# A change to a kernel

A Trainium2 kernel in raw Bass. Each change is traced through the code before it is run; then its result is given, and at the end why.

## The inputs

From the reference program:

~~~python
kernel_name = 'mk_adaln_d1_jaxref_r8_d2fa8e'
~~~

The reference program's inputs, by name, type and shape:

~~~text
L0_attn_x: float32 [2, 512, 256]
L0_attn_w_qkv: float32 [256, 768]
L0_attn_w_o: float32 [256, 256]
L0_attn_dw1: float32 [256, 1, 4, 128]
L0_attn_qkw: float32 [1, 4, 128, 4, 16]
L0_attn_dd_w: float32 [256, 1, 64]
L0_ffn_router_w: float32 [256, 8]
L0_ffn_gate_w: float32 [8, 256, 256]
L0_ffn_up_w: float32 [8, 256, 256]
L0_ffn_down_w: float32 [8, 256, 256]
L0_ffn_shared_gate_w: float32 [256, 256]
L0_ffn_shared_up_w: float32 [256, 256]
L0_ffn_shared_down_w: float32 [256, 256]
L0_c: float32 [2, 256]
L0_wmod: float32 [256, 1536]
~~~

## The kernel

This version passes the check below. Parts that the changes do not touch are left out, as marked.

~~~python
import concourse.bass as bass
from concourse import mybir
from contextlib import ExitStack, contextmanager
P = 128
F32 = mybir.dt.float32
BF16 = mybir.dt.bfloat16
ALU = mybir.AluOpType
ACT = mybir.ActivationFunctionType
AX = mybir.AxisListType
MASKED = 1e30
class Done:
    def __init__(self, sem):
        self.sem, self.base, self.n = sem, 0, 0
    def mark(self, ins, by=1):
        ins.then_inc(self.sem, by)
        self.n += by
        return self.base + self.n
    def now(self):
        return self.base + self.n
    def enter(self, var, per):
        saved = (self.base, self.n)
        self.base, self.n = self.base + self.n + var * per, 0
        return saved
    def leave(self, saved, times, per):
        assert self.n == per, (self.n, per)
        self.base, self.n = saved[0], saved[1] + times * per
def adaln_layer(nc, x, w_qkv, w_oT, dw1, qkw, dd_w, router_w, gate_w, up_w, down_w,
                shared_gate, shared_up, shared_down, cT, wmod, slots_in, slots_out, out):
    BT, D = x.shape
    B = cT.shape[1]
    T = BT // B
    NT = BT // P
    TI = T // P
    KT = D // P
    C, _, M4 = qkw.shape
    N = M4 // 4
    HD = D // N
    R = 2
    G = N // 4
    E = router_w.shape[1]
    F = gate_w.shape[2]
    NSLOT = slots_in.shape[0] // P
    EW = KT * 2 * F + (F // P) * D
    QSCALE = -float(HD) ** -0.5
    LN_EPS, RMS_EPS = 1e-5, 1e-6
    TRI = [P * (t * (t + 1) // 2) for t in range(TI + 1)]
    TRK = [P * (TI * s - s * (s - 1) // 2) for s in range(TI + 1)]
    assert D == 256 and N == 16 and C == 4 and TI == 4 and F == D and E == 8
    assert NSLOT * P >= BT + E * (P - 1) and NSLOT % 4 == 0
    with ExitStack() as ctx:
        def sb(name, shape, dt=F32):
            return ctx.enter_context(nc.sbuf_tensor(name, shape, dt))
        def sem(name):
            return ctx.enter_context(nc.semaphore(name))
        bank = [ctx.enter_context(nc.psum_tensor(f"bank{i}", [P, 512], F32)) for i in range(8)]
        xs = sb("xs", [P, NT, D])
        mod = sb("mod", [P, B, 6 * D])
        ident = sb("ident", [P, P])
# ... lines 59 to 70 left out
        ddw_s = sb("ddw_s", [P, KT, 64])
# ... lines 72 to 74 left out
        W = sb("W", [P, NT, C * M4])
        DD = sb("DD", [P, NT, 64])
        big = sb("big", [P, E * EW])
        cut = [0]
        def part(*shape):
            n = shape[0] * shape[1]
            cut[0] += n
            return big[:, cut[0] - n:cut[0]].rearrange("p (a b) -> p a b", a=shape[0])
        V = part(NT, D)
        QK = part(NT, 2 * D)
        QT = part(KT, T)
        KTr = part(KT, T)
        QW = part(R * KT, T)
        KW = part(R * KT, T)
        assert cut[0] <= E * EW
        QC = sb("QC", [P, G, T])
        KC = sb("KC", [P, G, T])
        HQ = sb("HQ", [P, R, TRI[TI]])
        HK = sb("HK", [P, R, TRK[TI]])
        Hp = early[:, :].rearrange("p (r n) -> p r n", r=R)
        O = sb("O", [P, TI, D])
        VK = sb("VK", [P, TI, N, 2, HD])
# ... lines 97 to 100 left out
        DG = sb("DG", [P, 2, TI, R, 2, P])
        late4 = sb("late4", [P, 4096])
        Hk = late4[:, 0:R * TRK[TI]].rearrange("p (r n) -> p r n", r=R)
        VW = DG[:, 0, :, :, :, :].rearrange("p s r j c -> p s r (j c)")
        X = sb("X", [P, 4, T])
        Xf = X[:, :, :].rearrange("p a n -> p (a n)")
        XH = [Xf[:, 0:TRI[TI]], late4[:, R * TRK[TI]:R * TRK[TI] + TRI[TI]]]
        Y = sb("Y", [P, 2, T])
        YT = [Y[:, 1, 2 * P:3 * P], Y[:, 1, 0:2 * P], Xf[:, TRI[TI]:TRI[TI] + 3 * P], Y[:, 0, :]]
        hT = sb("hT", [P, 2, KT, P])
        ZT = [Y[:, 1, 3 * P:4 * P], late4[:, R * TRK[TI] + TRI[TI]:], Xf[:, TRI[TI] + 3 * P:TRI[TI] + 6 * P],
              hT[:, :, :, :].rearrange("p a k t -> p (a k t)")]
        PT = sb("PT", [P, 2, T])
# ... lines 114 to 118 left out
        c_rows = [Y[:, i // 2, D + P * (i % 2):D + P * (i % 2) + P] for i in range(KT * B)]
        RD = sb("RD", [P, 2 * TI, P])
        h = Y[:, :, 0:D]
        late = DG[:, 1, :, :, :, :].rearrange("p a b c d -> p (a b c d)")
        gl = late[:, 0:1024].rearrange("p (a n) -> p a n", a=2)
        gh = late[:, 1024:2048].rearrange("p (a c t) -> p a c t", a=2, c=C)
        wmod_s = [QC[:, :, :].rearrange("p a b -> p (a b)")[:, 0:6 * D],
                  KC[:, :, :].rearrange("p a b -> p (a b)")[:, 0:6 * D]]
        stackv = late4
        stack = [stackv[:, 512 * i:512 * i + 512] for i in range(5)]
        sq = DG[:, 0, :, :, :, :].rearrange("p a b c d -> p (a b c d)")[:, 0:1024]
# ... lines 130 to 134 left out
        RING = 4
# ... lines 136 to 144 left out
        before = sb("before", [P, P])
# ... lines 146 to 160 left out
        dve_step, pe_step, pool_step = sem("dve_step"), sem("pe_step"), sem("pool_step")
        pool_ready, ones_ready = sem("pool_ready"), sem("ones_ready")
        c_exp, c_ready, mod_mm, mod_copied = (sem(n) for n in ("c_exp", "c_ready", "mod_mm", "mod_copied"))
        var_ready, root_ready = sem("var_ready"), sem("root_ready")
        h_ready, hT_mm, hT_ready = sem("h_ready"), sem("hT_mm"), sem("hT_ready")
        dwh_mm, g_sq, g_arg, g_tanh, g_ready = (sem(n) for n in ("dwh_mm", "g_sq", "g_arg", "g_tanh", "g_ready"))
        proj_mm, proj_copied = sem("proj_mm"), sem("proj_copied")
        stack_ready, stack_mm, stack_act, stack_dve = (sem(n) for n in ("stack_ready", "stack_mm", "stack_act", "stack_dve"))
        hh_mm, hq_copied, hk_copied = sem("hh_mm"), sem("hq_copied"), sem("hk_copied")
        rows_ready, w2_ready, pair_ready, vw_ready = sem("rows_ready"), sem("w2_ready"), sem("pair_ready"), sem("vw_ready")
        own_read, sums_clear, term_ready, rsum_ready, w1r_ready, rd_ready, hk_added = (
            sem(n) for n in ("own_read", "sums_clear", "term_ready", "rsum_ready", "w1r_ready", "rd_ready", "hk_added"))
        logit_mm, logit_read, prod_ready = sem("logit_mm"), sem("logit_read"), sem("prod_ready")
# ... lines 174 to 183 left out
        C_LOGIT, C_PT, C_HP, C_ONE, C_E, C_X1 = 16, 8, 8, 1, 2, 1
        STEPS = 4 * TI
        T_LAG, C_LAG, V_LAG = 6, 7, 8
        P_LAG = 2
        def at(k):
            return k % TI, k // TI % 4
        @contextmanager
        def counted(done, loop, times, per):
            with loop as var:
                saved = done.enter(var, per)
                yield var
                done.leave(saved, times, per)
        def run_groups(fori, step, lag):
            for k in range(lag):
                step(0, k, False)
            with fori(0, G - 1) as g:
                for k in range(lag, STEPS + lag):
                    step(g, k, False)
            for k in range(lag, STEPS + lag):
                step(G - 1, k, True)
        def bc(ap, axis, n):
            a = ap.unsqueeze(axis)
            shape = list(a.shape)
            shape[axis] = n
            return a.broadcast_to(shape)
        def weight(b, t, c, r, head):
            flat = W[:, :, :].rearrange("p t w -> p (t w)")
            return flat[:, bass.ds(b * (TI * C * M4) + head + (t * C * M4 + c * M4 + r * N), 1)]
        def weights_of(tile):
            return W[:, bass.ds(tile, 1), :].rearrange("p a (c i n) -> p (a c) i n", c=C, i=4)
        def expert_weights(base, e=None):
            if e is None:
                w = base
            else:
                w = base[:, bass.ds(e * EW, EW)]
            return (w[:, 0:2 * KT * F].rearrange("p (k n) -> p k n", k=KT),
                    w[:, 2 * KT * F:EW].rearrange("p (k n) -> p k n", k=F // P))
        LAG = 3
        def run_experts(fori, step):
            for j in range(-NT, LAG):
                step(0, j, False)
            with fori(0, NSLOT // RING - 1) as i:
                for j in range(LAG, RING + LAG):
                    step(i, j, False)
            for j in range(LAG, RING + LAG):
                step(NSLOT // RING - 1, j, True)
        def there(j, last):
            return j >= -NT and (j < RING or not last)
# ... lines 232 to 247 left out
            def load_expert(base, gate, up, down, landed):
                g, d = expert_weights(base)
                sp.dma_start(g[:, :, 0:F], gate.rearrange("(k p) n -> p k n", p=P)).then_inc(landed, 16)
                sp.dma_start(g[:, :, F:2 * F], up.rearrange("(k p) n -> p k n", p=P)).then_inc(landed, 16)
                sp.dma_start(d, down.rearrange("(k p) n -> p k n", p=P)).then_inc(landed, 16)
# ... lines 253 to 269 left out
        def _(pool):
# ... lines 271 to 297 left out
            with pool.Fori(0, B) as b:
# ... lines 299 to 321 left out
                def diagonals(g, p, s):
                    pool.wait_ge(w2_ready, (b * G + g) * 2 + (p + 1))
                    pool.tensor_tensor(DG[:, p, s, :, :, :], bc(bc(ident[:, :], 1, 2), 1, R),
                                       bc(Wk2[:, s, :, 2 * p:2 * p + 2], 3, P), ALU.mult).then_inc(pair_ready, 1)
# ... lines 326 to 332 left out
                pool.memset(Hp[:, :, :], 0.0).then_inc(sums_clear, 1)
                def step(g, k, last):
                    def term(k):
                        t, m = at(k)
                        y = YT[t][:, 0:P * (t + 1)]
                        pool.wait_ge(prod_ready, (b * G + g) * STEPS + (k + 1))
                        pool.sem_inc(pool_step, 1)
                        pool.tensor_tensor(y, y, ZT[t][:, 0:P * (t + 1)], ALU.add).then_inc(term_ready, 1)
                    def prepare(k):
                        gk, p = (g, 1) if k % STEPS < 8 else (g + 1, 0)
                        if p == 1 or not last:
                            if k % 2 == 0:
                                copy_rows(gk, p, k % 8 // 2, (b * G + g) * STEPS + (k + P_LAG + 1))
                            else:
                                diagonals(gk, p, k % 8 // 2)
# ... lines 348 to 351 left out
                run_groups(pool.Fori, step, P_LAG)
                pool.wait_ge(logit_read, (b + 1) * G * STEPS - 8 + C_LOGIT)
                for s in range(TI):
                    for r in range(R):
# ... lines 356 to 359 left out
            for t in range(NT):
                pool.wait_ge(rows_scaled, t + 1)
                pool.indirect_dma_start(out=slots_in[:, :], out_offset=bass.IndirectOffsetOnAxis(ap=row_of[:, t:t + 1], axis=0),
                                        in_=rows[:, t, :], in_offset=None).then_inc(d_scatter, 16)
            pool.wait_ge(d_scatter, 16 * NT)
            for r in range(RING):
                pool.dma_start(slot_x[:, r, :], slots_in[P * r:P * (r + 1), :]).then_inc(d_slot[r], 16)
            with pool.Fori(0, NSLOT // RING - 1) as i:
                for r in range(RING):
                    pool.wait_ge(xT_mm, i * RING + (r + 1))
                    pool.dma_start(slot_x[:, r, :], slots_in[bass.ds(i * (RING * P) + (RING + r) * P, P), :]).then_inc(d_slot[r], 16)
            for r in range(RING):
                pool.wait_ge(d_y[r], 16 * (NSLOT // RING + 1))
            for t in range(NT):
                pool.indirect_dma_start(out=back[:, t, :], out_offset=None, in_=slots_out[:, :],
                                        in_offset=bass.IndirectOffsetOnAxis(ap=row_of[:, t:t + 1], axis=0)).then_inc(d_back[t], 16)
        @block.scalar
        def _(act):
            act.sem_inc(pt_ready, C_E)
            act.sem_inc(hmT_ready, C_E)
            act.sem_inc(xT_ready, C_E)
            act.sem_inc(proj_copied, C_E)
            act.wait_ge(d_c, 16)
            act.activation(c_e[:, 0, :], c_s[:, :], ACT.Exp, scale=-1.0).then_inc(c_exp, 1)
            for i in range(3 * B):
                act.wait_ge(mod_mm, i + 1)
                act.activation(mod[:, i // 3, 512 * (i % 3):512 * (i % 3) + 512], bank[i][:, :], ACT.Copy).then_inc(mod_copied, 1)
            def root(i, n):
                act.wait_ge(var_ready, i + 1)
                act.activation(nw[:, 1, 0:n], nw[:, 0, 0:n], ACT.Sqrt).then_inc(root_ready, 1)
            root(0, NT)
            with act.Fori(0, B) as b:
                for t in range(TI):
                    tile, p = b * TI + t, t % 2
                    bk = bank[4 * p:4 * p + 4]
                    act.wait_ge(hT_mm, tile + 1)
                    act.activation(hT[:, p, :, :], bk[0][:, 0:D].rearrange("p (k t) -> p k t", k=KT), ACT.Copy).then_inc(hT_ready, 1)
                    act.wait_ge(dwh_mm, tile + 1)
                    act.activation(gl[:, p, :], bk[2][:, :], ACT.Square).then_inc(g_sq, 1)
                    act.wait_ge(g_arg, tile + 1)
                    act.activation(gl[:, p, :], gl[:, p, :], ACT.Tanh, scale=0.7978845608028654).then_inc(g_tanh, 1)
                    act.wait_ge(proj_mm, tile + 1)
                    act.activation(QK[:, tile, 0:D], bk[1][:, 0:D], ACT.Copy, scale=QSCALE)
                    act.activation(QK[:, tile, D:2 * D], bk[1][:, D:2 * D], ACT.Copy)
                    act.activation(V[:, tile, :], bk[0][:, D:2 * D], ACT.Copy)
                    act.activation(DD[:, tile, :], bk[3][:, D:D + 64], ACT.Tanh)
                    act.activation(W[:, tile, :], bk[3][:, 0:D], ACT.Copy, scale=0.5).then_inc(proj_copied, 1)
            root(1, 64)
            with act.Fori(0, B) as b:
                for t in range(TI):
                    tile = b * TI + t
                    act.wait_ge(stack_mm, tile * 5 + 1)
                    act.activation(QC[:, :, P * t:P * (t + 1)], bank[0][:, :].rearrange("p (a t) -> p a t", t=P), ACT.Copy).then_inc(stack_act, 1)
                    act.wait_ge(stack_mm, tile * 5 + 3)
                    act.activation(KC[:, :, P * t:P * (t + 1)], bank[2][:, :].rearrange("p (a t) -> p a t", t=P), ACT.Copy).then_inc(stack_act, 1)
                    act.wait_ge(stack_mm, tile * 5 + 5)
                    act.activation(QT[:, :, P * t:P * (t + 1)], bank[4][:, 0:2 * P].rearrange("p (a t) -> p a t", t=P), ACT.Copy)
                    act.activation(KTr[:, :, P * t:P * (t + 1)], bank[4][:, 2 * P:4 * P].rearrange("p (a t) -> p a t", t=P), ACT.Copy).then_inc(stack_act, 1)
                for t in range(TI):
                    for r in range(R):
                        n = 4 * t + 2 * r
                        act.wait_ge(hh_mm, b * 16 + (n + 1))
                        act.activation(HQ[:, r, TRI[t]:TRI[t + 1]], bank[n % 8][:, 0:P * (t + 1)], ACT.Copy).then_inc(hq_copied, 1)
                act.wait_ge(hq_copied, (b + 1) * 8)
                def step(g, k, last):
                    base = (b * G + g) * STEPS
                    def product(k):
                        t, m = at(k)
                        if k % 8 == 0:
                            act.wait_ge(w2_ready, (b * G + g) * 2 + (k // 8 + 1))
                        act.wait_ge(logit_read, base + (k - 3 + C_LOGIT))
                        act.activation(YT[t][:, 0:P * (t + 1)], HQ[:, 0, TRI[t]:TRI[t + 1]], ACT.Copy, scale=Wq2[:, t, 0, m:m + 1])
                        act.activation(ZT[t][:, 0:P * (t + 1)], HQ[:, 1, TRI[t]:TRI[t + 1]], ACT.Copy,
                                       scale=Wq2[:, t, 1, m:m + 1]).then_inc(prod_ready, 1)
                    def exponential(k):
                        t, m = at(k)
                        x = XH[m % 2][:, TRI[t]:TRI[t + 1]]
                        act.wait_ge(logit_read, base + (k + 1 + C_LOGIT))
                        act.activation(x, x, ACT.Exp, bias=rowmin[:, t:t + 1], scale=-1.0,
                                       accum_out=rowsum[:, t:t + 1]).then_inc(exp_done, 1)
                    def diagonal(k):
                        t, m = at(k)
                        act.wait_ge(rsum_ready, base + (k + 1))
                        act.activation(RD[:, m % 2 * TI + t, :], ident[:, :], ACT.Copy, scale=rsum[:, t:t + 1]).then_inc(rd_ready, 1)
                    def transposed(k):
                        s, m = at(k)
                        act.wait_ge(pt_mm, base + (k + 1 + C_PT))
                        act.wait_ge(pv_mm, base + (k - 1 + C_E))
                        act.wait_ge(hk_added, base + (k - 1 + C_HP))
                        act.activation(PT[:, k % 2, 0:P * (TI - s)], bank[4 + k % 2][:, 0:P * (TI - s)], ACT.Copy).then_inc(pt_ready, 1)
                    if k == 0:
                        product(0)
# ... lines 452 to 478 left out
            def step(i, j, last):
                def slot_transposed(j):
                    act.wait_ge(xT_mm, i * RING + (j + 1))
                    act.wait_ge(gu_mm, i * RING + (NT + j - 1))
                    act.activation(slot_xT[:, j % 2, :, :], bank[6 + j % 2][:, 0:D].rearrange("p (k t) -> p k t", k=KT), ACT.Copy).then_inc(xT_ready, 1)
                def tanh(j):
                    act.wait_ge(gu_mm, i * RING + (NT + j + 1))
                    act.wait_ge(hm_ready, i * RING + (NT + j - 1 + C_E))
                    act.activation(Y[:, j % 2, 0:F], bank[j % 2][:, 0:F], ACT.Tanh, scale=0.5).then_inc(th_ready, 1)
                def hidden_transposed(j):
                    act.wait_ge(hmT_mm, i * RING + (NT + j + 1 + C_E))
                    act.wait_ge(dn_mm, i * RING + (NT + j - 1 + C_E))
                    act.activation(hT[:, j % 2, :, :], bank[2 + j % 2][:, 0:F].rearrange("p (k t) -> p k t", k=KT), ACT.Copy).then_inc(hmT_ready, 1)
                if j >= 0 and there(j, last):
                    slot_transposed(j)
# ... lines 494 to 499 left out
        def _(dve):
            done = Done(dve_done)
            def wait(v):
                dve.wait_ge(dve_done, v)
# ... lines 504 to 512 left out
            dve.wait_ge(c_exp, 1)
            wait(done.mark(dve.tensor_scalar(c_e[:, 1, :], c_e[:, 0, :], 1.0, None, ALU.add)))
            wait(done.mark(dve.reciprocal(c_e[:, 2, :], c_e[:, 1, :])))
            wait(done.mark(dve.tensor_tensor(c_e[:, 0, :], c_e[:, 2, :], c_s[:, :], ALU.mult)))
# ... lines 517 to 519 left out
            def layernorm_stats():
                for t in range(NT):
                    v = done.mark(dve.bn_stats(stats[:, t, :], xs[:, t, :]))
                wait(v)
                for t in range(NT):
                    v = done.mark(dve.bn_aggr(mean_var[:, t, :], stats[:, t, :]))
                wait(v)
                dve.tensor_scalar(nw[:, 0, 0:NT], mean_var[:, :, 1], LN_EPS, None, ALU.add).then_inc(var_ready, 1)
            def rsqrt(i, n, r):
                dve.wait_ge(root_ready, i + 1)
                wait(done.mark(dve.reciprocal(r, nw[:, 1, 0:n])))
                wait(done.mark(dve.tensor_tensor(nw[:, 2, 0:n], r, r, ALU.mult)))
                wait(done.mark(dve.tensor_tensor(nw[:, 2, 0:n], nw[:, 2, 0:n], nw[:, 0, 0:n], ALU.mult)))
                wait(done.mark(dve.tensor_scalar(nw[:, 2, 0:n], nw[:, 2, 0:n], -0.5, 1.5, ALU.mult, ALU.add)))
                wait(done.mark(dve.tensor_tensor(r, r, nw[:, 2, 0:n], ALU.mult)))
            dve.wait_ge(d_x, 16)
            layernorm_stats()
            rsqrt(0, NT, rstd[:, :])
            dve.wait_ge(mod_copied, 3 * B)
            for o in (1, 4):
                v = done.mark(dve.tensor_scalar(mod[:, :, o * D:(o + 1) * D], mod[:, :, o * D:(o + 1) * D], 1.0, None, ALU.add))
            for o in (2, 5):
                gate = mod[:, :, o * D:(o + 1) * D]
                up, low = (sq[:, i * B * D:(i + 1) * B * D].rearrange("p (b d) -> p b d", b=B) for i in range(2))
                done.mark(dve.tensor_scalar(up, gate, 0.0, None, ALU.is_ge))
                wait(done.mark(dve.tensor_scalar(low, gate, 0.0, None, ALU.is_lt)))
                done.mark(dve.scalar_tensor_tensor(up, gate, 0.25, up, ALU.max, ALU.mult))
                wait(done.mark(dve.scalar_tensor_tensor(low, gate, -0.25, low, ALU.min, ALU.mult)))
                wait(done.mark(dve.tensor_tensor(gate, up, low, ALU.add)))
            def modulated(dst, tile, b, scale, shift):
                wait(done.mark(dve.tensor_scalar(dst, xs[:, tile, :], mean_var[:, tile, 0:1], rstd[:, bass.ds(tile, 1)], ALU.subtract, ALU.mult)))
                wait(done.mark(dve.tensor_tensor(dst, dst, mod[:, b, scale * D:(scale + 1) * D], ALU.mult)))
                return dve.tensor_tensor(dst, dst, mod[:, b, shift * D:(shift + 1) * D], ALU.add)
            PER = 3 * TI
            with dve.Fori(0, B) as b:
                saved = done.enter(b, PER)
                modulated(h[:, 0, :], b * TI, b, 1, 0).then_inc(h_ready, 1)
                for t in range(TI):
                    tile, p = b * TI + t, t % 2
                    pre = bank[4 * p + 2]
                    if t + 1 < TI:
                        modulated(h[:, 1 - p, :], tile + 1, b, 1, 0).then_inc(h_ready, 1)
                    dve.wait_ge(g_sq, tile + 1)
                    wait(done.mark(dve.tensor_scalar(gl[:, p, :], gl[:, p, :], 0.044715, 1.0, ALU.mult, ALU.add)))
# ... lines 564 to 566 left out
                done.leave(saved, B, PER)
            dve.wait_ge(proj_copied, NT + C_E)
            w1 = W[:, :, :].rearrange("p t (c i n) -> p (t c) (i n)", c=C, i=4)[:, :, 0:2 * N]
            wait(done.mark(dve.tensor_tensor(sq.rearrange("p (a b) -> p a b", b=2 * N), w1, w1, ALU.mult)))
            wait(done.mark(dve.tensor_reduce(nw[:, 0, :], sq.rearrange("p (a b) -> p a b", b=N), AX.X, ALU.add)))
            dve.tensor_scalar(nw[:, 0, :], nw[:, 0, :], 1.0 / N, RMS_EPS, ALU.mult, ALU.add).then_inc(var_ready, 1)
            rsqrt(1, 64, rrms[:, :])
            w1 = W[:, :, :].rearrange("p t (c i n) -> p (t c) i n", c=C, i=4)[:, :, 0:2, :]
            done.mark(dve.tensor_tensor(w1, w1, bc(rrms[:, :].rearrange("p (a i) -> p a i", i=2), 3, N), ALU.mult))
            for o in (0, 2 * N):
                v = done.mark(dve.tensor_scalar(DD[:, :, o:o + N], DD[:, :, o:o + N], 1.0, None, ALU.add))
            wait(v)
            dve.wait_ge(pool_ready, 1)
            PER_B = TI + 2 * G + TI * 2
            with dve.Fori(0, B) as b:
                saved_b = done.enter(b, PER_B)
                for t in range(TI):
                    tile = b * TI + t
                    w = weights_of(tile)
                    q3 = QK[:, tile, 0:D].rearrange("p (n h) -> p n h", n=N)
# ... lines 587 to 615 left out
                def step(g, k, last):
                    base = (b * G + g) * STEPS
                    def logits(k):
                        t, m = at(k)
                        dve.wait_ge(logit_mm, base + (k + 1))
                        dve.wait_ge(term_ready, base + (k + 1))
                        dve.wait_ge(pt_mm, base + (k - 7 + C_PT))
                        dve.wait_ge(hp_added, base + (k - 7 + C_HP))
                        dve.sem_inc(dve_step, 1)
                        dve.tensor_tensor_reduce(out=XH[m % 2][:, TRI[t]:TRI[t + 1]], in0=bank[k % 4][:, 0:P * (t + 1)], in1=YT[t][:, 0:P * (t + 1)],
                                                 scale=1.0, scalar=3e38, op0=ALU.add, op1=ALU.min,
                                                 accum_out=rowmin[:, t:t + 1]).then_inc(logit_read, 1)
                    def sum_inverted(k):
                        t, m = at(k)
                        dve.wait_ge(exp_done, base + (k + 1))
                        dve.reciprocal(rsum[:, t:t + 1], rowsum[:, t:t + 1]).then_inc(rsum_ready, 1)
                    def weights(k):
                        t, m = at(k)
                        dve.wait_ge(rsum_ready, base + (k + 1))
                        dve.wait_ge(hp_added, base + (k - 3 + C_HP))
                        head = g * 4 + (m + k // STEPS * 4)
                        w = W[:, :, :].rearrange("p t w -> p (t w)")[:, bass.ds(b * (TI * C * M4) + head + (t * C * M4 + 2 * M4), 2 * N)]
                        dve.tensor_scalar(w1r[:, t, :], w[:, 0:N + 1:N], rsum[:, t:t + 1], None, ALU.mult).then_inc(w1r_ready, 1)
                    def query_sums(k):
                        t, m = at(k)
                        dve.wait_ge(w1r_ready, base + (k + 1))
                        dve.wait_ge(hp_added, base + (k - 3 + C_HP))
                        for r in range(R):
                            hp = Hp[:, r, TRI[t]:TRI[t + 1]]
                            ins = dve.scalar_tensor_tensor(hp, XH[m % 2][:, TRI[t]:TRI[t + 1]], w1r[:, t, r:r + 1], hp, ALU.mult, ALU.add)
                        ins.then_inc(hp_added, 1)
                    def key_sums(k):
                        s, m = at(k)
                        dve.wait_ge(pt_ready, base + (k + 1 + C_E))
                        dve.wait_ge(hk_added, base + (k - 3 + C_HP))
                        for r in range(R):
                            hk = Hk[:, r, TRK[s]:TRK[s + 1]]
                            ins = dve.scalar_tensor_tensor(hk, PT[:, k % 2, 0:P * (TI - s)], weight(b, s, 3, r, g * 4 + (m + k // STEPS * 4)), hk, ALU.mult, ALU.add)
                        ins.then_inc(hk_added, 1)
                    def own_outputs(p):
                        n0 = g * 4 + 2 * p
                        own = bank[6 + p][:, 0:TI * 4 * HD].rearrange("p (t j u h) -> p t j u h", t=TI, j=2, u=2)
                        o = O[:, :, bass.ds(n0 * HD, 2 * HD)].rearrange("p t (j h) -> p t j h", j=2)
                        dve.wait_ge(pv_mm, base + (8 * p + 8 + C_E))
                        wait(done.mark(dve.tensor_tensor(o, own[:, :, :, 0, :], bc(DD[:, bass.ds(b * TI, TI), bass.ds(n0 + 2 * N, 2)], 3, HD), ALU.mult)))
                        dve.tensor_tensor(o, own[:, :, :, 1, :], o, ALU.add).then_inc(own_read, 1)
                    if k >= 1 and (k - 1 < STEPS or not last):
                        sum_inverted(k - 1)
                    if k < STEPS or not last:
                        logits(k)
                    if k >= 1 and (k - 1 < STEPS or not last):
                        if k == 1:
                            dve.wait_ge(sums_clear, b + 1)
                        weights(k - 1)
                        query_sums(k - 1)
                    if k >= V_LAG:
                        if k - V_LAG < STEPS or not last:
                            key_sums(k - V_LAG)
                        if (k - V_LAG) % 8 == 0 and k > V_LAG:
                            own_outputs((k - V_LAG) // 8 - 1)
                def fori(lo, hi):
                    return counted(done, dve.Fori(lo, hi), hi - lo, 2)
                run_groups(fori, step, V_LAG + 1)
                def combine(t):
# ... lines 680 to 692 left out
                def residual(t):
                    tile, p = b * TI + t, t % 2
                    dve.wait_ge(ao_mm, tile + 1)
                    wait(done.mark(dve.tensor_tensor(ou[:, 0, :], bank[6 + p][:, 0:D], mod[:, b, 2 * D:3 * D], ALU.mult)))
                    dve.tensor_tensor(xs[:, tile, :], xs[:, tile, :], ou[:, 0, :], ALU.add).then_inc(x1_ready, 1)
                    dve.wait_ge(x1_ready, tile + 1 + C_X1)
                wait(done.now())
                dve.wait_ge(own_read, (b + 1) * G * 2 + C_E)
                for i in range(TI + 1):
                    if i < TI:
                        combine(i)
                    if i >= 1:
                        residual(i - 1)
# ... lines 706 to 712 left out
            wait(done.mark(dve.tensor_copy(rl[:, :, :], bank[2][:, 0:NT * E].rearrange("p (t e) -> p t e", e=E))))
            wait(done.mark(dve.tensor_reduce(rbest[:, :], rl[:, :, :], AX.X, ALU.max)))
            dve.tensor_tensor(rone[:, :, :], rl[:, :, :], bc(rbest[:, :], 2, E), ALU.is_equal).then_inc(r_max, 1)
            dve.wait_ge(r_max, 1)
            wait(done.mark(dve.tensor_scalar(rl[:, :, :], bc(eio[:, :], 1, NT), -float(E), None, ALU.add)))
            wait(done.mark(dve.tensor_tensor(rone[:, :, :], rone[:, :, :], rl[:, :, :], ALU.mult)))
            wait(done.mark(dve.tensor_reduce(rstd[:, :], rone[:, :, :], AX.X, ALU.min)))
            dve.tensor_tensor(rone[:, :, :], rl[:, :, :], bc(rstd[:, :], 2, E), ALU.is_equal).then_inc(one_ready, 1)
            dve.wait_ge(one_ready, 1)
            dve.wait_ge(half_ready, 1)
            wait(done.mark(dve.tensor_scalar(rbest[:, :], rbest[:, :], 0.5, 0.5, ALU.mult, ALU.add)))
            for t in range(NT):
                dve.tensor_scalar(rows[:, t, :], rows[:, t, :], rbest[:, t:t + 1], None, ALU.mult).then_inc(rows_scaled, 1)
            dve.wait_ge(rank_mm, 1)
            cnt = bank[3][:, NT * E:(NT + 1) * E]
# ... lines 728 to 742 left out
            wait(done.mark(dve.tensor_reduce(slot_e[:, :], ended, AX.X, ALU.add)))
            dve.tensor_scalar(slot_expert[:, :], slot_e[:, :], float(E - 1), None, ALU.min).then_inc(slot_known, 1)
            def step(i, j, last):
                def hidden(j):
                    p = j % 2
                    dve.wait_ge(th_ready, i * RING + (NT + j + 1))
                    wait(done.mark(dve.scalar_tensor_tensor(Y[:, p, 0:F], Y[:, p, 0:F], 1.0, bank[p][:, 0:F], ALU.add, ALU.mult)))
                    dve.wait_ge(hmT_mm, i * RING + (NT + j - 1 + C_E))
                    dve.scalar_tensor_tensor(X[:, p, 0:F], bank[p][:, F:2 * F], 0.5, Y[:, p, 0:F], ALU.mult, ALU.mult).then_inc(hm_ready, 1)
                def output(j):
                    y = bank[4 + j % 2][:, 0:D]
                    dve.wait_ge(dn_mm, i * RING + (NT + j + 1 + C_E))
                    if j < 0:
                        t = NT + j
                        dve.tensor_tensor(ou[:, t % 2, :], y, mod[:, t // TI, 5 * D:6 * D], ALU.mult).then_inc(dn_read, 1)
                        dve.wait_ge(dn_read, t + 1 + C_E)
                        v = done.mark(dve.tensor_tensor(xs[:, t, :], xs[:, t, :], ou[:, t % 2, :], ALU.add))
# ... lines 760 to 770 left out
            def fori(lo, hi):
                return counted(done, dve.Fori(lo, hi), hi - lo, RING)
            run_experts(fori, step)
            for t in range(NT):
                dve.wait_ge(d_back[t], 16)
                if t >= 2:
                    dve.wait_ge(out_ready, t - 1)
                wait(done.mark(dve.tensor_tensor(ou[:, t % 2, :], back[:, t, :], mod[:, t // TI, 5 * D:6 * D], ALU.mult)))
                dve.tensor_tensor(xs[:, t, :], xs[:, t, :], ou[:, t % 2, :], ALU.add).then_inc(out_ready, 1)
        @block.tensor
        def _(pe):
            pe.sem_inc(pt_mm, C_PT)
            pe.sem_inc(pv_mm, C_E)
            pe.sem_inc(hmT_mm, C_E)
            pe.sem_inc(dn_mm, C_E)
            pe.wait_ge(c_ready, 1)
            pe.wait_ge(d_wm, 16 * KT)
            for b in range(B):
                for j in range(3):
                    for k in range(KT):
                        mm = pe.matmul(bank[3 * b + j][:, :], c_rows[k * B + b], wmod_s[k][:, 512 * j:512 * j + 512], start=(k == 0), stop=(k == KT - 1))
                    mm.then_inc(mod_mm, 1)
            pe.wait_ge(pool_ready, 1)
            pe.wait_ge(d_w, 16 * 6)
            pe.wait_ge(mod_copied, 3 * B)
            with pe.Fori(0, B) as b:
                for t in range(TI):
                    tile, p = b * TI + t, t % 2
                    bk = bank[4 * p:4 * p + 4]
                    pe.wait_ge(h_ready, tile + 1)
                    pe.wait_ge(proj_copied, tile - 1 + C_E)
                    for k in range(KT):
                        mm = pe.transpose(bk[0][:, k * P:(k + 1) * P], h[:, p, k * P:(k + 1) * P], ident[:, :])
                    mm.then_inc(hT_mm, 1)
                    pe.wait_ge(hT_ready, tile + 1)
                    for c in range(C):
                        for k in range(KT):
                            mm = pe.matmul(bk[2][:, c * P:(c + 1) * P], dw1_s[:, k, c * P:(c + 1) * P], hT[:, p, k, :], start=(k == 0), stop=(k == KT - 1))
                    mm.then_inc(dwh_mm, 1)
                    for k in range(KT):
                        pe.matmul(bk[1][:, :], hT[:, p, k, :], wqkv_s[:, k, 0:2 * D], start=(k == 0), stop=(k == KT - 1))
                    for k in range(KT):
                        pe.matmul(bk[0][:, D:2 * D], hT[:, p, k, :], wqkv_s[:, k, 2 * D:3 * D], start=(k == 0), stop=(k == KT - 1))
                    for k in range(KT):
                        pe.matmul(bk[3][:, D:D + 64], hT[:, p, k, :], ddw_s[:, k, :], start=(k == 0), stop=(k == KT - 1))
                    pe.wait_ge(g_ready, tile + 1)
                    for c in range(C):
                        mm = pe.matmul(bk[3][:, c * M4:(c + 1) * M4], gh[:, p, c, :], qkw_s[:, c, :], start=True, stop=True)
                    mm.then_inc(proj_mm, 1)
            pe.wait_ge(proj_copied, NT + C_E)
            with pe.Fori(0, B) as b:
                for t in range(TI):
                    tile = b * TI + t
                    if t > 0:
                        pe.wait_ge(stack_act, 3 * tile)
                        pe.wait_ge(stack_dve, 2 * tile)
                    for i in range(4):
# ... lines 828 to 852 left out
                pe.sem_inc(pe_step, 1)
                def step(g, k, last):
                    base = (b * G + g) * STEPS
                    def logits(k):
# ... lines 857 to 866 left out
                        for s in range(t + 1):
                            for r in range(R):
                                off = TRK[s] + P * (t - s)
                                pe.matmul(bk[:, s * P:(s + 1) * P], HK[:, r, off:off + P], DG[:, p, s, r, j, :], start=False, stop=False)
                        pe.matmul(bk[:, t * P:(t + 1) * P], ident_b[:, :], mask_b[:, :], start=False, stop=True).then_inc(logit_mm, 1)
                    def transposes(k):
                        s, m = at(k)
                        pe.wait_ge(rd_ready, base + (k - s + TI))
                        pe.wait_ge(pt_ready, base + (k - 1 + C_E))
                        for t in range(s, TI):
                            mm = pe.matmul(bank[4 + k % 2][:, (t - s) * P:(t - s + 1) * P], XH[m % 2][:, TRI[t] + s * P:TRI[t] + (s + 1) * P],
                                           RD[:, m % 2 * TI + t, :], start=True, stop=True)
                        mm.then_inc(pt_mm, 1)
# ... lines 880 to 903 left out
                def sums_transposes(t):
                    if t >= 2:
                        pe.wait_ge(hp_ready, b * 8 + 2 * t - 2)
                    for r in range(R):
                        for s in range(t + 1):
                            mm = pe.transpose(bank[t % 2 * 2 + r][:, s * P:(s + 1) * P], Hp[:, r, TRI[t] + s * P:TRI[t] + (s + 1) * P], ident[:, :])
                        mm.then_inc(hp_mm, 1)
# ... lines 911 to 924 left out
                def output_transposes(t):
                    pe.wait_ge(o_ready, (b * TI + t + 1) * 3)
                    for k in range(KT):
                        mm = pe.transpose(bank[6 + t % 2][:, D + k * P:D + (k + 1) * P], O[:, t, k * P:(k + 1) * P], ident[:, :])
                    mm.then_inc(oT_mm, 1)
                def projection(t):
                    pe.wait_ge(oT_ready, b * TI + t + 1)
                    for k in range(KT):
                        mm = pe.matmul(bank[6 + t % 2][:, 0:D], hT[:, t % 2, k, :], woT_s[:, k, :], start=(k == 0), stop=(k == KT - 1))
                    mm.then_inc(ao_mm, 1)
# ... lines 935 to 956 left out
            def routing():
                flat = rone[:, :, :].rearrange("p t e -> p (t e)")
                pe.wait_ge(one_ready, 1)
                pe.matmul(bank[3][:, 0:NT * E], before[:, :], flat, start=True, stop=False, skip_group_check=True)
                for d in range(1, NT):
                    pe.matmul(bank[3][:, d * E:NT * E], ones[:, :], flat[:, 0:(NT - d) * E], start=False, stop=(d == NT - 1), skip_group_check=True)
                for t in range(NT):
                    mm = pe.matmul(bank[3][:, NT * E:(NT + 1) * E], ones[:, :], flat[:, t * E:(t + 1) * E], start=False, stop=(t == NT - 1), skip_group_check=True)
                mm.then_inc(rank_mm, 1)
            def step(i, j, last):
                def slot_transposes(j):
                    r = j % RING
                    if j == 0 and i == 0:
                        pe.wait_ge(slot_known, 1)
                        pe.wait_ge(d_gu, 16 * 3 * E)
                    pe.wait_ge(d_slot[r], (i + j // RING + 1) * 16)
                    pe.wait_ge(xT_ready, i * RING + (j - 1 + C_E))
                    for k in range(KT):
                        mm = pe.transpose(bank[6 + j % 2][:, k * P:(k + 1) * P], slot_x[:, r, k * P:(k + 1) * P], ident[:, :])
                    mm.then_inc(xT_mm, 1)
                def expert_of(j):
                    return pe.value_load(slot_expert[0:1, bass.ds(i * RING + j, 1)], min_val=0, max_val=E - 1)
                def gate_up(j):
                    if j == -NT:
                        pe.wait_ge(d_shared, 16 * 3)
                    if j < 0:
                        src, (w, _) = x2T[:, :, P * (NT + j):P * (NT + j + 1)], expert_weights(shared_s)
                    else:
                        pe.wait_ge(xT_ready, i * RING + (j + 1 + C_E))
                        src, (w, _) = slot_xT[:, j % 2, :, :], expert_weights(big, expert_of(j))
                    pe.wait_ge(hm_ready, i * RING + (NT + j - 1 + C_E))
                    for c in range(KT):
                        mm = pe.matmul(bank[j % 2][:, :], src[:, c, :], w[:, c, :], start=(c == 0), stop=(c == KT - 1))
                    mm.then_inc(gu_mm, 1)
                def hidden_transposes(j):
                    pe.wait_ge(hm_ready, i * RING + (NT + j + 1 + C_E))
                    pe.wait_ge(hmT_ready, i * RING + (NT + j - 1 + C_E))
                    if j == -NT + 1:
                        pe.wait_ge(route_ready, 1)
                    for c in range(KT):
                        mm = pe.transpose(bank[2 + j % 2][:, c * P:(c + 1) * P], X[:, j % 2, c * P:(c + 1) * P], ident[:, :])
                    mm.then_inc(hmT_mm, 1)
                def down(j):
                    _, w = expert_weights(shared_s) if j < 0 else expert_weights(big, expert_of(j))
                    pe.wait_ge(hmT_ready, i * RING + (NT + j + 1 + C_E))
                    pe.wait_ge(dn_read, i * RING + (NT + j - 1 + C_E))
                    for c in range(F // P):
                        mm = pe.matmul(bank[4 + j % 2][:, 0:D], hT[:, j % 2, c, :], w[:, c, :], start=(c == 0), stop=(c == KT - 1))
                    mm.then_inc(dn_mm, 1)
# ... lines 1006 to 1016 left out
def kernel(L0_attn_x, L0_attn_w_qkv, L0_attn_w_o, L0_attn_dw1, L0_attn_qkw, L0_attn_dd_w, L0_ffn_router_w,
# ... lines 1018 to 1044 left out
    for name, a in laid_out:
        a = np.ascontiguousarray(a)
        arrays["in_" + name] = a
        args.append(nc.dram_tensor("in_" + name, a.shape, mb.dt.from_np(a.dtype), kind="ExternalInput").ap())
    slot_tiles = -(-(b * t + 8 * 127) // 512) * 4
    for name in ("slots_in", "slots_out"):
        args.append(nc.dram_tensor(name, (slot_tiles * 128, d), mb.dt.float32, kind="Internal").ap())
    out = nc.dram_tensor("out_x", (b * t, d), mb.dt.float32, kind="ExternalOutput").ap()
# ... lines 1053 to 1056 left out
~~~

## The check

Each version is built for the chip and then run in the instruction-level simulator with its race detector on. The run must end, and the outputs must be finite and agree with the reference within bounds. A version can fail by a data race, a semaphore race, a deadlock, NaN or inf, wrong values, a read of memory that it has not written, or a refusal by the build. The simulator fills memory that was never written with NaN and refuses most reads of bytes that still belong to an earlier tile. The race detector takes semaphore waits and drains, with what follows from them, as order. Queue order serves between TensorE's matmuls and transposes, except in the row-tile case below; on another engine it does not order a compute instruction's write after an earlier compute instruction's read, whatever the distance. It also counts as data races, when nothing orders them, two engines on one PSUM bank and 32-partition quadrant, reads included; two matmuls from different row tiles of one tiling mode into one bank and quadrant; and two Pool instructions in which different Q7 cores both read or both write the same 16 partitions, the cores being counted from each operand's start partition. A wait on an engine's compute instruction covers its earlier compute instructions. Most reads of SBUF or PSUM bytes last written under another tensor's name are refused, padding included.

## Change 1, to the kernel above

~~~diff
--- before.py
+++ after.py
@@ -164,7 +164,7 @@
         var_ready, root_ready = sem("var_ready"), sem("root_ready")
         h_ready, hT_mm, hT_ready = sem("h_ready"), sem("hT_mm"), sem("hT_ready")
         dwh_mm, g_sq, g_arg, g_tanh, g_ready = (sem(n) for n in ("dwh_mm", "g_sq", "g_arg", "g_tanh", "g_ready"))
-        proj_mm, proj_copied = sem("proj_mm"), sem("proj_copied")
+        qkv_mm, proj_mm, proj_copied = sem("qkv_mm"), sem("proj_mm"), sem("proj_copied")
         stack_ready, stack_mm, stack_act, stack_dve = (sem(n) for n in ("stack_ready", "stack_mm", "stack_act", "stack_dve"))
         hh_mm, hq_copied, hk_copied = sem("hh_mm"), sem("hq_copied"), sem("hk_copied")
         rows_ready, w2_ready, pair_ready, vw_ready = sem("rows_ready"), sem("w2_ready"), sem("pair_ready"), sem("vw_ready")
@@ -381,29 +381,41 @@
             act.sem_inc(proj_copied, C_E)
             act.wait_ge(d_c, 16)
             act.activation(c_e[:, 0, :], c_s[:, :], ACT.Exp, scale=-1.0).then_inc(c_exp, 1)
-            for i in range(3 * B):
-                act.wait_ge(mod_mm, i + 1)
-                act.activation(mod[:, i // 3, 512 * (i % 3):512 * (i % 3) + 512], bank[i][:, :], ACT.Copy).then_inc(mod_copied, 1)
+            def modulation(j, b):
+                act.wait_ge(mod_mm, j * B + b + 1)
+                act.activation(mod[:, b, 512 * j:512 * j + 512], bank[(j * B + b) % 4][:, :], ACT.Copy).then_inc(mod_copied, 1)
+            for b in range(B):
+                modulation(0, b)
             def root(i, n):
                 act.wait_ge(var_ready, i + 1)
                 act.activation(nw[:, 1, 0:n], nw[:, 0, 0:n], ACT.Sqrt).then_inc(root_ready, 1)
             root(0, NT)
             with act.Fori(0, B) as b:
+                def transposed(t):
+                    act.wait_ge(hT_mm, b * TI + t + 1)
+                    if t >= 2:
+                        act.wait_ge(qkv_mm, b * TI + t - 1)
+                    act.activation(hT[:, t % 2, :, :], bank[4 * (t % 2)][:, 0:D].rearrange("p (k t) -> p k t", k=KT), ACT.Copy).then_inc(hT_ready, 1)
+                transposed(0)
                 for t in range(TI):
                     tile, p = b * TI + t, t % 2
                     bk = bank[4 * p:4 * p + 4]
-                    act.wait_ge(hT_mm, tile + 1)
-                    act.activation(hT[:, p, :, :], bk[0][:, 0:D].rearrange("p (k t) -> p k t", k=KT), ACT.Copy).then_inc(hT_ready, 1)
                     act.wait_ge(dwh_mm, tile + 1)
                     act.activation(gl[:, p, :], bk[2][:, :], ACT.Square).then_inc(g_sq, 1)
                     act.wait_ge(g_arg, tile + 1)
                     act.activation(gl[:, p, :], gl[:, p, :], ACT.Tanh, scale=0.7978845608028654).then_inc(g_tanh, 1)
-                    act.wait_ge(proj_mm, tile + 1)
+                    act.wait_ge(qkv_mm, tile + 1)
                     act.activation(QK[:, tile, 0:D], bk[1][:, 0:D], ACT.Copy, scale=QSCALE)
+                    if t + 1 < TI:
+                        transposed(t + 1)
                     act.activation(QK[:, tile, D:2 * D], bk[1][:, D:2 * D], ACT.Copy)
                     act.activation(V[:, tile, :], bk[0][:, D:2 * D], ACT.Copy)
+                    act.wait_ge(proj_mm, tile + 1)
                     act.activation(DD[:, tile, :], bk[3][:, D:D + 64], ACT.Tanh)
                     act.activation(W[:, tile, :], bk[3][:, 0:D], ACT.Copy, scale=0.5).then_inc(proj_copied, 1)
+            for j in (1, 2):
+                for b in range(B):
+                    modulation(j, b)
             root(1, 64)
             with act.Fori(0, B) as b:
                 for t in range(TI):
@@ -535,17 +547,19 @@
             dve.wait_ge(d_x, 16)
             layernorm_stats()
             rsqrt(0, NT, rstd[:, :])
-            dve.wait_ge(mod_copied, 3 * B)
-            for o in (1, 4):
-                v = done.mark(dve.tensor_scalar(mod[:, :, o * D:(o + 1) * D], mod[:, :, o * D:(o + 1) * D], 1.0, None, ALU.add))
-            for o in (2, 5):
-                gate = mod[:, :, o * D:(o + 1) * D]
-                up, low = (sq[:, i * B * D:(i + 1) * B * D].rearrange("p (b d) -> p b d", b=B) for i in range(2))
-                done.mark(dve.tensor_scalar(up, gate, 0.0, None, ALU.is_ge))
-                wait(done.mark(dve.tensor_scalar(low, gate, 0.0, None, ALU.is_lt)))
-                done.mark(dve.scalar_tensor_tensor(up, gate, 0.25, up, ALU.max, ALU.mult))
-                wait(done.mark(dve.scalar_tensor_tensor(low, gate, -0.25, low, ALU.min, ALU.mult)))
-                wait(done.mark(dve.tensor_tensor(gate, up, low, ALU.add)))
+            dve.wait_ge(mod_copied, B)
+            wait(done.mark(dve.tensor_scalar(mod[:, :, D:2 * D], mod[:, :, D:2 * D], 1.0, None, ALU.add)))
+            def gates(b):
+                part = lambda o: mod[:, bass.ds(b, 1), o * D:(o + 1) * D].rearrange("p b d -> p (b d)")
+                wait(done.mark(dve.tensor_scalar(part(4), part(4), 1.0, None, ALU.add)))
+                for i, o in enumerate((2, 5)):
+                    gate = part(o)
+                    up, low = (late[:, (2 * i + u) * D:(2 * i + u + 1) * D] for u in range(2))
+                    done.mark(dve.tensor_scalar(up, gate, 0.0, None, ALU.is_ge))
+                    wait(done.mark(dve.tensor_scalar(low, gate, 0.0, None, ALU.is_lt)))
+                    done.mark(dve.scalar_tensor_tensor(up, gate, 0.25, up, ALU.max, ALU.mult))
+                    wait(done.mark(dve.scalar_tensor_tensor(low, gate, -0.25, low, ALU.min, ALU.mult)))
+                    wait(done.mark(dve.tensor_tensor(gate, up, low, ALU.add)))
             def modulated(dst, tile, b, scale, shift):
                 wait(done.mark(dve.tensor_scalar(dst, xs[:, tile, :], mean_var[:, tile, 0:1], rstd[:, bass.ds(tile, 1)], ALU.subtract, ALU.mult)))
                 wait(done.mark(dve.tensor_tensor(dst, dst, mod[:, b, scale * D:(scale + 1) * D], ALU.mult)))
@@ -577,7 +591,7 @@
                 v = done.mark(dve.tensor_scalar(DD[:, :, o:o + N], DD[:, :, o:o + N], 1.0, None, ALU.add))
             wait(v)
             dve.wait_ge(pool_ready, 1)
-            PER_B = TI + 2 * G + TI * 2
+            PER_B = TI + 2 * G + TI * 2 + 11
             with dve.Fori(0, B) as b:
                 saved_b = done.enter(b, PER_B)
                 for t in range(TI):
@@ -667,10 +681,11 @@
                         if k == 1:
                             dve.wait_ge(sums_clear, b + 1)
                         weights(k - 1)
+                    if k >= V_LAG and (k - V_LAG < STEPS or not last):
+                        key_sums(k - V_LAG)
+                    if k >= 1 and (k - 1 < STEPS or not last):
                         query_sums(k - 1)
                     if k >= V_LAG:
-                        if k - V_LAG < STEPS or not last:
-                            key_sums(k - V_LAG)
                         if (k - V_LAG) % 8 == 0 and k > V_LAG:
                             own_outputs((k - V_LAG) // 8 - 1)
                 def fori(lo, hi):
@@ -696,6 +711,7 @@
                     wait(done.mark(dve.tensor_tensor(ou[:, 0, :], bank[6 + p][:, 0:D], mod[:, b, 2 * D:3 * D], ALU.mult)))
                     dve.tensor_tensor(xs[:, tile, :], xs[:, tile, :], ou[:, 0, :], ALU.add).then_inc(x1_ready, 1)
                     dve.wait_ge(x1_ready, tile + 1 + C_X1)
+                gates(b)
                 wait(done.now())
                 dve.wait_ge(own_read, (b + 1) * G * 2 + C_E)
                 for i in range(TI + 1):
@@ -785,23 +801,27 @@
             pe.sem_inc(dn_mm, C_E)
             pe.wait_ge(c_ready, 1)
             pe.wait_ge(d_wm, 16 * KT)
-            for b in range(B):
-                for j in range(3):
+            def modulation(j):
+                for b in range(B):
                     for k in range(KT):
-                        mm = pe.matmul(bank[3 * b + j][:, :], c_rows[k * B + b], wmod_s[k][:, 512 * j:512 * j + 512], start=(k == 0), stop=(k == KT - 1))
+                        mm = pe.matmul(bank[(j * B + b) % 4][:, :], c_rows[k * B + b], wmod_s[k][:, 512 * j:512 * j + 512], start=(k == 0), stop=(k == KT - 1))
                     mm.then_inc(mod_mm, 1)
+            modulation(0)
             pe.wait_ge(pool_ready, 1)
             pe.wait_ge(d_w, 16 * 6)
-            pe.wait_ge(mod_copied, 3 * B)
+            pe.wait_ge(mod_copied, B)
             with pe.Fori(0, B) as b:
+                def h_transposes(t):
+                    tile, p = b * TI + t, t % 2
+                    pe.wait_ge(h_ready, tile + 1)
+                    pe.wait_ge(proj_copied, tile - 1 + C_E)
+                    for k in range(KT):
+                        mm = pe.transpose(bank[4 * p][:, k * P:(k + 1) * P], h[:, p, k * P:(k + 1) * P], ident[:, :])
+                    mm.then_inc(hT_mm, 1)
+                h_transposes(0)
                 for t in range(TI):
                     tile, p = b * TI + t, t % 2
                     bk = bank[4 * p:4 * p + 4]
-                    pe.wait_ge(h_ready, tile + 1)
-                    pe.wait_ge(proj_copied, tile - 1 + C_E)
-                    for k in range(KT):
-                        mm = pe.transpose(bk[0][:, k * P:(k + 1) * P], h[:, p, k * P:(k + 1) * P], ident[:, :])
-                    mm.then_inc(hT_mm, 1)
                     pe.wait_ge(hT_ready, tile + 1)
                     for c in range(C):
                         for k in range(KT):
@@ -812,12 +832,18 @@
                     for k in range(KT):
                         pe.matmul(bk[0][:, D:2 * D], hT[:, p, k, :], wqkv_s[:, k, 2 * D:3 * D], start=(k == 0), stop=(k == KT - 1))
                     for k in range(KT):
-                        pe.matmul(bk[3][:, D:D + 64], hT[:, p, k, :], ddw_s[:, k, :], start=(k == 0), stop=(k == KT - 1))
+                        mm = pe.matmul(bk[3][:, D:D + 64], hT[:, p, k, :], ddw_s[:, k, :], start=(k == 0), stop=(k == KT - 1))
+                    mm.then_inc(qkv_mm, 1)
+                    if t + 1 < TI:
+                        h_transposes(t + 1)
                     pe.wait_ge(g_ready, tile + 1)
                     for c in range(C):
                         mm = pe.matmul(bk[3][:, c * M4:(c + 1) * M4], gh[:, p, c, :], qkw_s[:, c, :], start=True, stop=True)
                     mm.then_inc(proj_mm, 1)
+            modulation(1)
+            modulation(2)
             pe.wait_ge(proj_copied, NT + C_E)
+            pe.wait_ge(mod_copied, 3 * B)
             with pe.Fori(0, B) as b:
                 for t in range(TI):
                     tile = b * TI + t
~~~

### Trace

1. The hunks in order.
 - New semaphore `qkv_mm`.
 - Scalar: `modulation(0, b)` runs early and j=1,2 run after the first loop. `transposed(t + 1)` is hoisted, and QK and V are copied under `qkv_mm`.
 - Vector start: waits `mod_copied` ≥ B and adds 1 to columns D:2D only. `gates(b)` uses `late` as scratch.
 - `PER_B` + 11.
 - `key_sums` goes before `query_sums`.
 - `gates(b)` is called before `wait(done.now())`.
 - Tensor: `modulation(j)` writes banks `(j * B + b) % 4`. `h_transposes` is hoisted, `qkv_mm` is incremented, and there is a wait on `mod_copied` ≥ 3B before the second loop.

2. Numbers. With D=256 and T=512, `c_rows` and the `3 * b + j` bank list fit B=2, NT=8. `modulation(0)` uses banks 0,1 (columns 0:512, shift and scale), j=1 banks 2,3, j=2 banks 0,1. Scalar waits `j * B + b + 1` = 1..6, matching the Tensor order of j outer, b inner. The column split agrees: only pieces 0 and 1 are read in the first loop, by `modulated(..., 1, 0)`, and both come from j=0. Scalar's later writes go to columns 512 and up, so they share no bytes with those reads.

3. Do the late modulation matmuls hit a bank still being read? Tile 6 used banks 0..3. Before `modulation(1)`, Tensor passed `g_ready` ≥ 8. That follows Scalar's tanh of tile 7, which stands behind tile 6's W copy in Scalar's queue; a wait on a compute instruction covers its engine's earlier compute instructions. The g_tanh wait itself is in left-out lines, but the in-place gl chain requires it. Tile 7 is read from banks 4..7. `modulation(2)` writes banks 0,1 while Scalar reads 2,3: disjoint.

4. Are the late operands intact? `wmod_s` lies in QC and KC, whose printed writers are Scalar copies behind `stack_mm`, after these matmuls. `c_rows` is Y columns 256:512. `h` takes only 0:256, and YT/ZT are written in the second loop, after Scalar passed `mod_mm` ≥ 6. Both survive.

5. First loop, hT slots. Tile 0: `transposed(0)` waits `hT_mm` 1. Tile 2 (slot 0) waits `qkv_mm` ≥ 1, covering tile 0's readers. At b=1, tile 4 overwrites tile 2's slot with no explicit wait, but Scalar already passed `qkv_mm` ≥ 4 at tile 3. Tile 5 overwrites tile 3's slot, covered by that same value.

6. Bank reuse by `h_transposes(t + 1)`. For tile 2 it waits `proj_copied` ≥ 1+2, so tile 0 is copied. For tile 4 the threshold is 5: tiles 0..2. For tile 7 it is 8: tiles 0..5, and slot 1 was tile 5's. Scalar reading bk[1] and bk[0] meets Tensor writing only bk[3] or the other half of the banks. Before Tensor writes the next tile's bk[0] upper half it waits `hT_ready`, so Scalar's read of that bank is over.

7. Can this stall? Tensor at tile t needs `h_ready` for t+1, which Vector gives before its `g_sq` wait of tile t. Scalar's `transposed(t + 1)` needs `hT_mm`, issued before Tensor waits `g_ready` t, and the tanh that this value follows is ahead of `transposed(t + 1)` on Scalar. `proj_copied` for t-1 sits in Scalar's previous iteration. No cycle.

8. Slots of h, gl and gh. Vector overwrites `h[1-p]` having passed `g_sq` of the previous tile, behind that tile's transposes. gh is rewritten after `g_sq` t, and dwh of tile t follows `proj_mm` of t-1 in Tensor order. Square on gl follows Scalar's wait for `proj_mm` of t-2. These orders are retained.

9. `gates(b)` marks: 1 + 2·5 = 11, equal to the addition. Reads of gate by both `scalar_tensor_tensor` finish before it is overwritten, since the second one's wait covers the first. Its input columns come from Scalar copies placed ahead of `root(1, 64)`, and Vector passed `root_ready` ≥ 2. Residual reads column block 2 only after `gates(b)`, and block 5 is used much later.

10. Scratch: `late[:, 0:1024]` is in DG[:, 1]. Could Tensor still read diagonals? Vector's `logits(15)` of the last group waited `logit_mm` at the end of that step, after all its HK·DG matmuls. VW is DG[:, 0], so the tail value work does not touch it. Could Pool write b=1's p=1 diagonals already? Its b=1 terms wait for `prod_ready`, which waits on Scalar past `hh_mm`, hence Tensor past b=0's projection, hence `combine` after `gates(0)`. The placement of `prepare` behind `term` is in left-out lines; the threshold `k + P_LAG + 1` fits it.

11. `key_sums` reorder. At k=8 it needs `pt_ready` for step 0. `logits(8)` already required `pt_mm` ≥ 1+8, that is transpose 0, and Scalar's copy needs only older pv and hk values, not `query_sums(7)`. w1r slots: `weights` waits for `query_sums` four steps back. rsum: the wait on `w1r_ready` in the previous step's `query_sums` covers its `weights` read. At the end `query_sums(15)` is at k=16 and `key_sums(15)` at k=23, so the final `hk_added` still covers both.

12. Legality: Vector works SBUF to SBUF with dynamic `bass.ds(b, 1)` as elsewhere, fp32. Each modulation output is one 512-column bank. Before the second Tensor loop, `mod_copied` ≥ 6 frees banks 0..3 and `proj_copied` the rest.

13. No fault found. The riskiest new access is `gates` scratch in DG[:, 1], closed by `dve.wait_ge(logit_mm, base + (k + 1))`. Remaining doubt is the unseen SP and Pool waits. A pass is forecast.

Verdict before the run: it passes the check (chance of passing: 85 in 100).

### Result

The version passed the check.

## Why change 1 passed

A near version failed with a data race:

~~~text
PsumBankConflict: PSUM bank conflict (core 0): Activation READ(bank3) and the earlier PE WRITE(bank3) both use PSUM bank 3, partitions 0-31, and nothing orders them: the earlier instruction is PE instruction #26 and engine Activation is only synchronized with PE instructions through #22.
Prior Instruction I-4702 :  PE Matmult out=[dt.float32@bank3_set+192:[[512, 128], [1, 64]]] in=[dt.float32@qkw_s_set+192:[[256, 128], [1, 64]], dt.float32@DG_set+3456:[[4096, 128], [1, 128]]] start_tensor_calc=True stop_tensor_calc=True tile_size=(128, 128) tile_position=(0, 0)  update:S[proj_mm]++1
[cut]
~~~

From that version to this one:

~~~diff
--- before.py
+++ after.py
@@ -411,6 +411,6 @@
                     act.activation(QK[:, tile, D:2 * D], bk[1][:, D:2 * D], ACT.Copy)
                     act.activation(V[:, tile, :], bk[0][:, D:2 * D], ACT.Copy)
+                    act.wait_ge(proj_mm, tile + 1)
                     act.activation(DD[:, tile, :], bk[3][:, D:D + 64], ACT.Tanh)
-                    act.wait_ge(proj_mm, tile + 1)
                     act.activation(W[:, tile, :], bk[3][:, 0:D], ACT.Copy, scale=0.5).then_inc(proj_copied, 1)
             for j in (1, 2):
~~~

The easiest place to break is Scalar's read of `bk[3]`. The change moves `act.wait_ge(proj_mm, tile + 1)` behind the QK and V copies, which need only `qkv_mm`. `bk[3]` stays in use longer: after `mm.then_inc(qkv_mm, 1)` Tensor still writes `bk[3][:, c * M4:(c + 1) * M4]` for four c values. The DD columns, `bk[3][:, D:D + 64]`, are complete at `qkv_mm`, but they share that bank. The wait stands directly before the `DD` activation, so both Scalar reads of the bank follow the last `gh` matmul.

The near version had the wait one line lower, between `DD` and `W`. Its message names an Activation read of bank3 against a PE matmul into `bank3_set+192` that updates `proj_mm`: the c=3 `gh` matmul of an even tile. The read is likely the `DD` Tanh, the only `bk[3]` read that the missing wait left exposed. No bytes overlap (columns 192:256 against 256:320).

The deciding rule is in the message and the Trainium skill's PSUM page: two engines on one bank and quadrant need an order, even at disjoint columns. The page describes `PSUM_COLLISION` and mostly wrong read data on trn2; not run there for this kernel.

The trace in hindsight. The forecast was right. The decisive place was not closed, however: step 6 says Scalar "meets Tensor writing only bk[3] or the other half of the banks" while it copies `bk[1]` and `bk[0]`, and stops before the `DD` and `W` reads of `bk[3]`. The moved `proj_mm` wait is never tested against those reads. Step 13 ranks the DG scratch as riskiest, while the near version's failure lay in bank 3. Recounted and sound: `gates` adds 1 + 2·5 = 11 marks, tile 7's transposes wait for `proj_copied` 8, and `logits(8)` waits for `pt_mm` 9 above base. Steps 3 and 10 rest partly on left-out lines (the `g_tanh` wait, Pool's `prepare`). The pass settles those doubts for the simulator.

To carry over. When a wait is split so that copies of finished PSUM data can start earlier, check for each read whether the other engine still writes anything in that bank and quadrant, even in other columns.
